# A change to a kernel

A Trainium2 kernel in raw Bass. Each change is traced through the code before it is run; then its result is given, and at the end why.

## The inputs

From the reference program:

~~~python
kernel_name = 'mk_cond_seq_d2_seqx_r8_4e9589'
~~~

The reference program's inputs, by name, type and shape:

~~~text
x: float32 [16, 128, 144]
cond_1152: float32 [16, 144]
L0_cond_w_adaln: float32 [144, 864]
L0_cond_b_adaln: float32 [864]
L0_cond_w_qkv: float32 [144, 432]
L0_cond_b_qkv: float32 [432]
L0_cond_w_proj: float32 [144, 144]
L0_cond_b_proj: float32 [144]
L0_cond_w_gate: float32 [144, 4]
L0_cond_w1: float32 [4, 144, 576]
L0_cond_b1: float32 [4, 576]
L0_cond_w2: float32 [4, 576, 144]
L0_cond_b2: float32 [4, 144]
L1_cond_ln1_w: float32 [144]
L1_cond_ln1_b: float32 [144]
L1_cond_wq: float32 [144, 144]
L1_cond_wk: float32 [144, 144]
L1_cond_wv: float32 [144, 144]
L1_cond_wo: float32 [144, 144]
L1_cond_wo_b: float32 [144]
L1_cond_ln2_w: float32 [144]
L1_cond_ln2_b: float32 [144]
L1_cond_fc1_w: float32 [144, 576]
L1_cond_fc1_b: float32 [576]
L1_cond_fc2_w: float32 [576, 144]
L1_cond_fc2_b: float32 [144]
L1_cond_ada_w: float32 [144, 864]
L1_cond_ada_b: float32 [864]
~~~

## The kernel

This version passes the check below. Parts that the changes do not touch are left out, as marked.

~~~python
from contextlib import ExitStack
import concourse.bass as bass
from concourse import mybir
ALU = mybir.AluOpType
ACT = mybir.ActivationFunctionType
AX = mybir.AxisListType
F32 = mybir.dt.float32
F32R = mybir.dt.float32r
BF16 = mybir.dt.bfloat16
P = 128
BATCH, SEQ, C = 16, 128, 144
HEADS, HD = 16, 9
EXPERTS, HID = 4, 576
SCALE = HD ** -0.5
EPS = (1e-6, 1e-5)
CM = P
CR = C - CM
SLOT = 32
NS = P // SLOT
G = 4
NG = BATCH // G
GT = G * SEQ
PAIRS = 2
HP = HEADS // PAIRS
HB = HP // 2
LEAD = 4
NP = PAIRS * BATCH
GP = PAIRS * G
OW = HD + 1
PARTS = 3
# ... lines 31 to 35 left out
MT0 = EXPERTS * HID // P
MT1 = 5
MSET = (0, 1, 3, 4)
def build(nc, x, cond, w_adaln, b_adaln, w_qkv, b_qkv, w_proj, b_proj, w_gate, w1, b1, w2, b2,
# ... lines 40 to 43 left out
    with ExitStack() as ctx:
# ... lines 45 to 48 left out
        s_pair = ctx.enter_context(nc.psum_tensor("s_pair", [P, 1024], F32))
        st_pair = ctx.enter_context(nc.psum_tensor("st_pair", [P, 1024], F32))
        bank = [s_pair[:, 0:512], s_pair[:, 512:1024], st_pair[:, 0:512], st_pair[:, 512:1024]]
# ... lines 52 to 60 stand in the diff
        stats = sb("stats", [P, G, 6])
        msum, mdif, sq2, mean, vdif, vown = [sb(n, [P, G]) for n in
# ... lines 63 to 71 left out
        r32 = sb("r32", [P, GT])
        hR = sb("hR", [P, GT], F32R)
        a_main = sb("a_main", [P, 4, BATCH])
        b_main = sb("b_main", [P, 4, BATCH])
        a_rest = sb("a_rest", [P, 4, BATCH])
        b_rest = sb("b_rest", [P, 4, BATCH])
        mask = sb("mask", [P, 2])
        lnm = sb("lnm", [P, 4])
        lnr = sb("lnr", [P, 4])
# ... lines 81 to 83 left out
        mod_sb = sb("mod_sb", [BATCH, 2, HALF])
# ... lines 85 to 97 left out
        w1_hi = sb("w1_hi", [P, N0], F32R)
        w1_lo = sb("w1_lo", [P, N0], F32R)
        w1_r = sb("w1_r", [P, N0], F32R)
        f1_hi = sb("f1_hi", [P, N1], F32R)
        f1_lo = sb("f1_lo", [P, N1], F32R)
        f1_r = sb("f1_r", [P, N1], F32R)
        sg = sb("sg", [P, EXPERTS])
        sgr = sb("sgr", [P, EXPERTS])
        wg_hi = sb("wg_hi", [P, EXPERTS], F32R)
        wg_lo = sb("wg_lo", [P, EXPERTS], F32R)
        wg_r = sb("wg_r", [P, EXPERTS], F32R)
        w2_sb = sb("w2_sb", [P, EXPERTS * MT1, C])
# ... lines 110 to 117 left out
        s1 = hid[:, o:o + N0]
        s1r = hid[:, o + N0:o + 2 * N0]
        o += 2 * N0
        sf = hid[:, o:o + N1]
        sfr = hid[:, o + N1:o + 2 * N1]
        parts = sb("parts", [P, 3, G, PARTS, SEQ], BF16)
        resid = sb("resid", [P, GT])
        QA = sb("QA", [P, G, HEADS, SEQ], BF16)
        KA = sb("KA", [P, G, HEADS, SEQ], BF16)
        V = sb("V", [P, 2 * G, HEADS, OW])
        mx = sb("mx", [P, HEADS])
        mp = sb("mp", [P, 2, HEADS], BF16)
        mT = sb("mT", [2 * HEADS, SEQ], BF16)
        pr = sb("pr", [P, 2, HP * SEQ])
# ... lines 132 to 137 stand in the diff
        aTr = sb("aTr", [CR + 1, SEQ])
# ... lines 139 to 142 left out
        beat = sb("beat", [P, EXPERTS, G, EXPERTS])
# ... lines 144 to 150 left out
        cw = sb("cw", [P, G, EXPERTS])
# ... lines 152 to 159 stand in the diff
            proj_mm att_t x_att g_att_ld0 g_att_ld1 g_mlp_ld gate_x cw_b mix_s mod_read
            gl_mm gl_c lg_T gate_s gate_e cw_s b2_s w1_mm gelu w2_mm acc_s acc_g x_mlp
# ... lines 162 to 164 left out
        def need(eng, name, value):
            if isinstance(value, int) and value <= 0:
                return
            eng.wait_ge(s[name], value)
        def xt(t):
# ... lines 170 to 190 stand in the diff
                    if r == -14:
                        late.append(("H_REST", n))
# ... lines 193 to 201 stand in the diff
                        late.append(("G_ATT", (a, 0)))
                    if r == 3:
                        late.append(("G_ATT", (a, 1)))
                else:
# ... lines 206 to 208 left out
                    if r == 1:
                        first.append(("MOMENTS", n))
                    if r in (2, 3):
# ... lines 212 to 234 stand in the diff
                    yield "MAX_T", B0 + b + 1
                yield from first
# ... lines 237 to 249 left out
                if h == 1 and 0 <= b - 1 < BATCH:
# ... lines 251 to 278 stand in the diff
            more, ahead = n + 1 < 4 * NG, n + 2 < 4 * NG
# ... lines 280 to 282 left out
            for m in range(tiles):
# ... lines 284 to 295 left out
                if more and m == (13 if L == 0 else 4):
                    yield "H_REST", n + 1
# ... lines 298 to 310 stand in the diff
                yield "DOWN", (L, g, i)
                yield from start.get(i, ())
# ... lines 313 to 315 left out
        def program():
            for L in range(2):
                yield from prologue(L)
                yield from attention_order(L)
                for g in range(NG):
                    yield from mlp_order(L, g)
        def rows(t):
# ... lines 323 to 328 stand in the diff
            ph, g = phase(n)
            return 2 * (NG * (ph // 2) + g) if ph % 2 == 0 else 2 * NG * (ph // 2 + 1)
        def need_inputs_used(eng, n):
            ph, g = phase(n - 1)
            need(eng, "v_mm", values_before(n))
            if n > 0 and ph % 2:
# ... lines 335 to 341 stand in the diff
        NLN = 16 * (4 + 4 * NS)
# ... lines 343 to 345 left out
        def _(sp):
# ... lines 347 to 358 left out
            for k in range(NS):
                sp.dma_start(sqr[0][SLOT * k:SLOT * k + CR, :], w_qkv[CM:C, :]).then_inc(s["ld_qkv0"], 16)
                sp.dma_start(sqr[0][SLOT * k + CR:SLOT * k + CR + 1, :],
                             b_qkv.unsqueeze(0)).then_inc(s["ld_qkv0"], 16)
            sp.dma_start(xd[:, G:], xv[:, G:]).then_inc(s["ld_x"], 16)
            for L, (w, b) in enumerate(((w_proj, b_proj), (wo, wo_b))):
                sp.dma_start(wo_m[L][:, :], w[0:CM, :]).then_inc(s["ld_wo"], 16)
# ... lines 366 to 372 stand in the diff
                sp.dma_start(lnm[:, i:i + 1], v[0:CM].unsqueeze(1)).then_inc(s["ld_ln"], 16)
# ... lines 374 to 383 stand in the diff
                yield
# ... lines 385 to 462 left out
            def store_gates(L):
                sp.wait_ge(s["gate_c"], 2 * L + 2)
                sp.dma_start(gate_dram[L].rearrange("w b c -> b w c"),
                             mod_sb[:, :, 2 * C:]).then_inc(s["gate_st"], 16)
                need(sp, "gate_st", 16 * (L + 1))
            def store_out(g):
                need(sp, "x_mlp", BATCH + G * (g + 1))
# ... lines 470 to 475 stand in the diff
                    store_parts(*i)
                if what == "LOAD":
                    load_qk(i)
# ... lines 479 to 489 stand in the diff
                    next(late, None)
# ... lines 491 to 493 left out
            sp.wait_ge(s["st_out"], 16 * NG)
        @block.gpsimd
        def _(pool):
            gp = nc.gpsimd
# ... lines 498 to 504 stand in the diff
            gp.memset(lnr[:, 2:3], 1.0)
            gp.memset(lnr[:, 3:4], 0.0).then_inc(s["pooled"], 1)
            pool.wait_ge(s["pooled"], 1)
            for m in (ident, identb):
# ... lines 509 to 556 stand in the diff
                    pool.wait_ge(s["ld_w2"], NW2)
                for j in range(G):
# ... lines 559 to 565 left out
                    gp.tensor_tensor(bw2[:, :, :], bw[:, 0:2, :], bw[:, 2:4, :],
                                     ALU.add).then_inc(s["b2_s"], 1)
                    pool.wait_ge(s["b2_s"], 3 * t + 2)
                    need(pool, "acc_s", 4 * (t - 2) + 1)
# ... lines 570 to 582 stand in the diff
        def _(act):
            sc = nc.scalar
            def h_main(n):
# ... lines 586 to 593 stand in the diff
                    last = sc.activation(h32[:, j * SEQ:(j + 1) * SEQ], PREP[:, j * SEQ:(j + 1) * SEQ],
                                         ACT.Identity, bias=b_main[:, ph, t:t + 1], scale=a_main[:, ph, t:t + 1])
                last.then_inc(s["h_main"], 1)
# ... lines 597 to 605 stand in the diff
                need_inputs_used(act, n)
                act.wait_ge(s["h_main"], n + 1)
                sc.copy(hhi[:, :], h32[:, :]).then_inc(s["h_hi"], 1)
                act.wait_ge(s["h_rest"], n + 1)
                sc.copy(hR[:, :], r32[:, :]).then_inc(s["r_hi"], 1)
            def part_a(a, t, src):
                n = rows(t)
                if t == 0:
                    need(act, "scr_w", 64 * a)
                act.wait_ge(s["qk_mm"], 3 * a + t + 1)
                sc.copy(parts[0:n, t, :, 0, :], by_batch(src, n)).then_inc(s["part_a"], 1)
# ... lines 617 to 623 stand in the diff
                    act.wait_ge(s["pooled"], 4)
                need(act, "pv_mm", GP * (a - 2) + PAIRS * 2 * (k + 1))
                b = G * (a % 2) + 2 * k
                sc.copy(V[:, b:b + 2, :, 0:HD].rearrange("p j h d -> p (j h) d"),
                        src[:, 0:2 * C].rearrange("p (h d) -> p h d", d=HD)).then_inc(s["v_ready"], 1)
# ... lines 629 to 636 left out
            def o_out(B):
                need(act, "pv_mm", PAIRS * (B + 1))
                need(act, "o_T", B)
                sc.copy(osb[:, :], bank[O_BANK[B % 2]][:, :]).then_inc(s["o_ev"], 1)
            def a_out(B):
                o_bank = bank[O_BANK[B % 2]]
                need(act, "a_T", B + 1)
                need(act, "proj_mm", B)
# ... lines 645 to 656 stand in the diff
                    last = sc.copy(w1_r[:, piece(k - 4)], s1r[:, piece(k - 4)])
                elif k == 8:
                    act.wait_ge(s["ld_f1"], 16 * (1 + 2 * NS))
                    sc.copy(f1_hi[:, :], sf)
                    last = sc.copy(wg_hi[:, :], sg[:, :])
                else:
                    sc.copy(wg_r[:, :], sgr[:, :])
                    last = sc.copy(f1_r[:, :], sfr)
                last.then_inc(s["wsplit"], 1)
            def gelu(L, g, m):
# ... lines 667 to 673 stand in the diff
                    sc.activation(hid[:, m * GT:(m + 1) * GT], bank[m % 4][:, :],
                                  ACT.Gelu_apprx_tanh).then_inc(s["gelu"], 1)
# ... lines 676 to 681 left out
                dst = hid[:, m * GT:(m + 1) * GT] if m < 4 else hid4[0:n, :]
                sc.activation(dst, bank[m % 4][0:n, :], ACT.Gelu).then_inc(s["f1_gelu"], 1)
            def logits_out(g):
                act.wait_ge(s["gl_mm"], g + 1)
                need(act, "lg_T", g)
                sc.copy(lgT[:, :], SMALL[0:EXPERTS, :]).then_inc(s["gl_c"], 1)
            act.wait_ge(s["ld_c"], 16)
            sc.activation(c_tmp[:, C:2 * C], c_nat[:, 0:C], ACT.Exp, scale=-1.0).then_inc(s["silu"], 1)
            act.wait_ge(s["cond_T"], 1)
# ... lines 691 to 707 stand in the diff
                    h_rest(i)
# ... lines 709 to 714 left out
                if what == "PV" and i % PAIRS == PAIRS - 1:
# ... lines 716 to 723 stand in the diff
                    gelu(*i)
# ... lines 725 to 730 left out
        def _(dve):
            v = nc.vector
            done = [0]
            def step(ins):
                done[0] += 1
                ins.then_inc(s["mod_done"], 1)
                dve.wait_ge(s["mod_done"], done[0])
            def weights(L):
# ... lines 739 to 741 left out
                for src, dst in ((sq[L], wp32), (sqr[L], wr32)):
# ... lines 743 to 746 left out
                    last = v.tensor_copy(dst[:, 2 * ROWS8:2 * C].rearrange("p (w h) -> p w h", w=2),
# ... lines 748 to 753 left out
                for k in (1, 3):
# ... lines 755 to 757 left out
                    last = v.tensor_tensor(wv_r[L][a:b, :], sqr[L][a:b, 2 * C:3 * C],
# ... lines 759 to 784 stand in the diff
                    dve.wait_ge(s["ld_x0" if g == 0 else "ld_x"], 16)
# ... lines 786 to 790 left out
                for j in range(G):
                    last = v.bn_stats(stats[:, j, :], xt(G * g + j))
# ... lines 793 to 821 left out
            def h_split(n):
# ... lines 823 to 825 left out
                half = slice(2 * SLOT, P)
                v.tensor_tensor(hR[half, :], r32[half, :], hR[half, :].bitcast(F32),
                                ALU.subtract).then_inc(s["h_ready"], 1)
# ... lines 829 to 836 stand in the diff
                dve.wait_ge(s["s_mm"], Pn + 1)
# ... lines 838 to 935 left out
            def setup():
# ... lines 937 to 946 left out
                dve.wait_ge(s["silu"], 1)
                step(v.tensor_scalar(c_tmp[:, 0:C], c_tmp[:, C:2 * C], 1.0, None, ALU.add))
                step(v.reciprocal(c_tmp[:, 2 * C:3 * C], c_tmp[:, 0:C]))
                v.tensor_tensor(c_nat[:, 0:C], c_nat[:, 0:C], c_tmp[:, 2 * C:3 * C],
                                ALU.mult).then_inc(s["silu"], 1)
# ... lines 952 to 959 stand in the diff
                if what == "STATS":
# ... lines 961 to 964 left out
                    norm_apply(*i)
# ... lines 966 to 978 stand in the diff
                    normalise(i)
# ... lines 980 to 992 left out
        def _(pe):
# ... lines 994 to 1033 stand in the diff
                    te.matmul(dst[:, c * C:(c + 1) * C], h32[:, tok], sq[L][:, 2 * C:3 * C], start=True, stop=False)
                    last = te.matmul(dst[:, c * C:(c + 1) * C], hR[:, tok], wv_r[L][:, :], start=False, stop=True)
                last.then_inc(s["v_mm"], 1)
            def scores(Pn):
                B, h = Pn // PAIRS, Pn % PAIRS
# ... lines 1039 to 1044 stand in the diff
                    pe.wait_ge(qk_ld[j], QK_LOADS * (a + 1))
                for i in range(HP):
                    last = te.matmul(s_pair[:, i * SEQ:(i + 1) * SEQ],
                                     QA[0:SROWS, j, HP * h + i, :], KA[0:SROWS, j, HP * h + i, :],
                                     start=True, stop=True)
                last.then_inc(s["s_mm"], 1)
            def scores_T(Pn):
                B, h = Pn // PAIRS, Pn % PAIRS
                j = B % G
                if Pn == 0:
# ... lines 1055 to 1060 stand in the diff
                for i in range(HP):
                    last = te.matmul(st_pair[:, i * SEQ:(i + 1) * SEQ],
                                     KA[0:MROWS, j, HP * h + i, :], QA[0:MROWS, j, HP * h + i, :],
                                     start=True, stop=True)
                last.then_inc(s["st_mm"], 1)
            def weigh(Pn):
                B, h = Pn // PAIRS, Pn % PAIRS
                a, j = B // G, B % G
                pe.wait_ge(s["exp_s"], Pn + 1)
# ... lines 1070 to 1077 stand in the diff
                                     V[:, G * (a % 2) + j, HP * h + i, :], pr[:, Pn % 2, i * SEQ:(i + 1) * SEQ],
                                     start=True, stop=True)
                last.then_inc(s["pv_mm"], 1)
            def out_T(B):
                o_bank = bank[O_BANK[B % 2]]
                pe.wait_ge(s["o_ev"], B + 1)
                for q in range(4):
                    last = te.transpose(o_bank[:, q * SEQ:(q + 1) * SEQ], osb[:, q * SEQ:(q + 1) * SEQ],
                                        ident[:, :])
                last.then_inc(s["o_T"], 1)
# ... lines 1088 to 1093 stand in the diff
                             mp[:, :, :].rearrange("p s h -> p (s h)"), identb[:, :]).then_inc(s["mt_mm"], 1)
            def att_T(B):
# ... lines 1096 to 1106 left out
                          stop=True).then_inc(s["proj_mm"], 1)
            def modulation(L, half):
# ... lines 1109 to 1130 stand in the diff
                te.transpose(SMALL[:, 0:BATCH], c_nat[:, 0:CM], ident[0:BATCH, 0:BATCH])
                te.transpose(SMALL[0:CR + 1, BATCH:2 * BATCH], c_nat[:, CM:C + 1],
# ... lines 1133 to 1142 stand in the diff
                    need(pe, "h_ready", NG * (2 * L + 1) + g + 1)
                    need(pe, "split_s", WPIECES)
# ... lines 1145 to 1149 left out
                hi, lo, rest = (w1_hi, w1_lo, w1_r) if L == 0 else (f1_hi, f1_lo, f1_r)
                last = product(bank[m % 4][0:n, :], hi, lo, rest, slice(m * P, m * P + n))
# ... lines 1152 to 1193 left out
            for what, i in program():
# ... lines 1195 to 1213 left out
                    att_T(i)
# ... lines 1215 to 1224 stand in the diff
                    logits(i)
# ... lines 1226 to 1239 left out
def kernel(**inputs):
# ... lines 1241 to 1245 left out
    for name in _INS:
        a = np.ascontiguousarray(inputs[name])
        arrays[f"in_{name}"] = a
        args.append(nc.dram_tensor(f"in_{name}", a.shape, mybir.dt.from_np(a.dtype),
# ... lines 1250 to 1253 left out
~~~

## The check

Each version is built for the chip and then run in the instruction-level simulator with its race detector on. The run must end, and the outputs must be finite and agree with the reference within bounds. A version can fail by a data race, a semaphore race, a deadlock, NaN or inf, wrong values, a read of memory that it has not written, or a refusal by the build. The simulator fills memory that was never written with NaN and refuses most reads of bytes that still belong to an earlier tile.

## Change 1, to the kernel above

~~~diff
--- before.py
+++ after.py
@@ -52,9 +52,10 @@
         bank += [ctx.enter_context(nc.psum_tensor(f"bank{i}", [P, 512], F32))[:, :] for i in range(4, 8)]
         O_BANK, PREP, SMALL = (4, 5), bank[6], bank[7]
         HALF = 3 * C
-        MOD_BANK = (bank[0][:, 0:P], PREP[:, 0:P])
-        MODT_BANK = ((bank[1], bank[2]), (PREP, PREP))
-        START_BANK = (PREP, bank[1], bank[2])
+        MOD_BANK = (bank[0][:, 0:P], SMALL[:, P:2 * P])
+        MODT_BANK = ((bank[1], bank[2]), (bank[2], bank[3]))
+        QK_BANK = ((PREP, bank[1], bank[2]), (PREP, bank[4], bank[5]), (PREP,) * 3, (PREP,) * 3)
+        V_BANK = ((PREP, bank[3]),) + ((PREP, PREP),) * 3
         xs = sb("xs", [P, BATCH * C])
         ident = sb("ident", [P, P])
         identb = sb("identb", [P, P], BF16)
@@ -132,6 +133,7 @@
         neg_one = pr[0:2, 0, :].bitcast(BF16)
         osb = sb("osb", [P, 512])
         wp32, wr32 = resid[:, 0:2 * C], osb[:, 0:2 * C]
+        first_resid = (resid, osb, pr[:, 1, 0:GT])
         rinv = sb("rinv", [P, HEADS])
         an = sb("an", [P, C + 1])
         aT = sb("aT", [P, SEQ])
@@ -152,8 +154,8 @@
         bw2 = sb("bw2", [P, 2, C])
         bias2 = sb("bias2", [P, 2, C])
         acc = sb("acc", [P, C])
-        names = """ld_x0 ld_x ld_c ld_ada0 ld_ada1 ld_ln ld_qkv0 ld_qkv1 ld_wo ld_w1 ld_f1 ld_w2
-            zeroed pooled neg_st silu cond_T cond_c mod_mm mod_done gate_c gate_st wsplit qk_weights split_s
+        names = """ld_x0 ld_x ld_c ld_ada0 ld_ada1 ld_ln ld_qkv0 ld_qkv1 ld_wo ld_s1 ld_w1 ld_f1 ld_w2
+            zeroed pooled neg_st silu cond_T cond_c mod_mm mod_T mod_done gate_c gate_st wsplit qk_weights split_s
             stats_s sums_s vars_s aggr_s rstd_s normed T_done h_main h_hi h_rest r_hi h_ready
             qk_mm part_a part_r part_b part_c scr_w v_mm v_ready
             s_mm max_s msplit mt_mm mt_c m_ld st_mm exp_s pv_mm o_ev o_T rinv_s an_s a_T a_c
@@ -170,21 +172,23 @@
             return xs[:, t * C:(t + 1) * C]
         def prep_order(L, p):
             n0, a0 = 2 * NG * L, NG * L
-            first, mid, late = [], [], []
+            pre, first, mid, late = [], [], [], []
             for i in range(1, G + 2):
                 n, a = n0 + i, a0 + i
                 if i < NG:
                     r = p - GP * i
-                    if r in (-20, -16):
-                        first.append(("APPLY", (n, (0, 1) if r == -20 else (2, 3))))
-                    if r == -23:
+                    if r == (-23 if i > 2 else -19):
                         first.append(("STATS", n))
-                    if r == -22:
+                    if r == (-22 if i > 2 else -18):
                         first.append(("MOMENTS", n))
+                    if r == (-20 if i > 2 else -17):
+                        first.append(("APPLY", (n, (0, 1))))
+                    if r == -16:
+                        first.append(("APPLY", (n, (2, 3))))
                     if -10 <= r <= -8:
                         first.append(("STORE", (a, r + 10)))
                     if -11 <= r <= -9:
-                        first.append(("PART_R", (a, r + 11)))
+                        pre.append(("PART_R", (a, r + 11)))
                         mid.append(("PART_B", (a, r + 11)))
                     if r == -15:
                         late.append(("H_MAIN", n))
@@ -193,9 +197,9 @@
                     if r == -13:
                         late.append(("H_SPLIT", n))
                     if -12 <= r <= -10:
-                        late.append(("QK", (a, r + 12, False)))
+                        late.append(("QK", (a, r + 12)))
                     if r in (-9, -8):
-                        late.append(("V", (a, r + 9, False)))
+                        late.append(("V", (a, r + 9)))
                     if -7 <= r <= -1 and r % 2:
                         late.append(("LOAD", G * a + (r + 7) // 2))
                     if r == -1:
@@ -212,23 +216,30 @@
                         first.append(("APPLY", (n, (0, 1) if r == 2 else (2, 3))))
                     if i == NG and r in (4, 5, 6):
                         late.append((("H_MAIN", "H_REST", "H_SPLIT")[r - 4], n))
+            if p == -2:
+                late.append(("LOAD", G * a0 + 3))
+            if p == 0:
+                late += [("G_ATT", (a0, 0)), ("G_ATT", (a0, 1))]
             if L == 0:
+                if p == -4:
+                    late += [("MODT", (1, 0)), ("MODT", (1, 1))]
+                if p == 2:
+                    late.append(("GATES", 1))
                 if p >= 0:
                     late.append(("LATE", None))
-                if 14 <= p < 24:
-                    mid.append(("ROUND_W", p - 14))
-                if 16 <= p < 26:
-                    late.append(("SPLIT_W", p - 16))
-                if p in (18, 19, 20):
-                    late.append(("MOD", p - 18))
+                if 13 <= p < 19:
+                    mid.append(("ROUND_W", p - 9))
+                if 15 <= p < 26:
+                    late.append(("SPLIT_W", p - 11))
             if p == NP - 2:
                 late.append(("G_MLP", NG * L))
-            return first, mid, late
+            return pre, first, mid, late
         def attention_order(L):
             B0, P0 = BATCH * L, NP * L
             for p in range(-LEAD, NP + 3):
                 b, h = p // PAIRS, p % PAIRS
-                first, mid, late = prep_order(L, p)
+                pre, first, mid, late = prep_order(L, p)
+                yield from pre
                 if p + LEAD < NP:
                     yield "MAX", P0 + p + LEAD
                 if h == 0 and 0 <= b + 1 < BATCH:
@@ -251,28 +262,38 @@
                     yield "ATT_T", B0 + b - 1
         UP_EARLY = 4
         def prologue(L):
-            n0, a0 = 2 * NG * L, NG * L
-            if L == 0:
-                for t in range(3):
-                    yield "QK", (0, t, True)
-                    yield "PART_R", (0, t)
-                    yield "PART_B", (0, t)
-                    yield "STORE", (0, t)
-                yield "STATS", 1
-                yield "MOMENTS", 1
-                yield "V", (0, 0, True)
-                yield "V", (0, 1, True)
-                for B in range(G):
-                    yield "LOAD", B
-                yield "APPLY", (1, (0, 1, 2, 3))
-            if L == 0:
-                yield "H_MAIN", 1
-                yield "H_REST", 1
-            yield "G_ATT", (a0, 0)
-            yield "G_ATT", (a0, 1)
-            yield "H_SPLIT", n0 + 1
-            yield "STATS", n0 + 2
-            yield "MOMENTS", n0 + 2
+            if L == 1:
+                return
+            yield "STATS", 1
+            yield "MOMENTS", 1
+            yield "QK", (0, 0)
+            yield "QK", (0, 1)
+            yield "PART_R", (0, 0)
+            yield "APPLY", (1, (0,))
+            yield "PART_B", (0, 0)
+            yield "STORE", (0, 0)
+            yield "QK", (0, 2)
+            yield "PART_R", (0, 1)
+            yield "APPLY", (1, (1,))
+            yield "PART_B", (0, 1)
+            yield "STORE", (0, 1)
+            yield "PART_R", (0, 2)
+            yield "APPLY", (1, (2, 3))
+            yield "PART_B", (0, 2)
+            yield "STORE", (0, 2)
+            yield "MODT", (0, 1)
+            yield "V", (0, 0)
+            yield "V", (0, 1)
+            for B in range(3):
+                yield "LOAD", B
+            yield "H_MAIN", 1
+            for k in range(4):
+                yield "ROUND_W", k
+                yield "SPLIT_W", k
+            yield "MOD", (1, 0)
+            yield "H_REST", 1
+            yield "H_SPLIT", 1
+            yield "MOD", (1, 1)
         def mlp_order(L, g):
             n = NG * (2 * L + 1) + g
             to_attention = L == 0 and g == NG - 1
@@ -298,13 +319,13 @@
             if more:
                 yield "H_SPLIT", n + 1
             a = NG
-            start = {0: [("QK", (a, 0, True))],
-                     1: [("PART_R", (a, 0)), ("PART_B", (a, 0)), ("STORE", (a, 0)), ("QK", (a, 1, True))],
-                     2: [("PART_R", (a, 1)), ("PART_B", (a, 1)), ("STORE", (a, 1)), ("QK", (a, 2, True))],
-                     3: [("PART_R", (a, 2)), ("PART_B", (a, 2)), ("STORE", (a, 2)), ("V", (a, 0, True))],
-                     4: [("V", (a, 1, True))],
-                     5: [("H_MAIN", n + 2)] + [("LOAD", G * a + j) for j in range(G)],
-                     6: [("H_REST", n + 2)]} if to_attention else {}
+            start = {0: [("QK", (a, t)) for t in range(3)]
+                     + [("PART_R", (a, 0)), ("PART_B", (a, 0)), ("STORE", (a, 0))],
+                     1: [("PART_R", (a, 1)), ("PART_B", (a, 1)), ("STORE", (a, 1)),
+                         ("PART_R", (a, 2)), ("PART_B", (a, 2)), ("STORE", (a, 2)), ("V", (a, 0)), ("V", (a, 1))],
+                     4: [("LOAD", G * a + j) for j in range(3)] + [("H_MAIN", n + 2)],
+                     5: [("H_REST", n + 2)],
+                     6: [("H_SPLIT", n + 2)]} if to_attention else {}
             norm = {0: [("STATS", n + 2)], 1: [("MOMENTS", n + 2)], 2: [("APPLY", (n + 2, (0, 1)))],
                     3: [("APPLY", (n + 2, (2, 3)))]} if ahead else {}
             for i in range(G * (2 - L)):
@@ -323,6 +344,8 @@
             return P if t > 0 else 2 * HEADS
         def by_batch(tile, n):
             return tile[0:n, :].rearrange("c (j t) -> c j t", j=G)
+        def resid_of(a, t):
+            return first_resid[t] if a % NG == 0 else resid
         def phase(n):
             return n // NG, n % NG
         def values_before(n):
@@ -335,7 +358,7 @@
                 need(eng, *(("w1_mm", MT0 * (g + 1)) if ph == 1 else ("f1_mm", MT1 * (g + 1))))
         def piece(k):
             return slice(k * HID, (k + 1) * HID)
-        WPIECES, MOD_STEPS = 18, 3
+        WPIECES = 15
         NADA = 16 * 3
         QK_LOADS = 16 * (1 + PARTS)
         NW2 = 16 * (2 * EXPERTS + 4)
@@ -366,7 +389,9 @@
                 sp.dma_start(wo_r[L][0:CR, :], w[CM:C, :]).then_inc(s["ld_wo"], 16)
                 sp.dma_start(wo_r[L][CR:CR + 1, :], b.unsqueeze(0)).then_inc(s["ld_wo"], 16)
             load_ada(1, ada_w, ada_b)
-            need(sp, "pooled", 1)
+            w1_c = w1.rearrange("e c h -> c e h")
+            sp.dma_start(s1.rearrange("p (e h) -> p e h", e=EXPERTS), w1_c[0:CM]).then_inc(s["ld_s1"], 16)
+            need(sp, "pooled", 3)
             sp.dma_start(KA[SROWS:MROWS, :, :, :].rearrange("p j h t -> p j (h t)"),
                          neg_one.unsqueeze(1).to_broadcast([2, G, HEADS * SEQ])).then_inc(s["neg_st"], 16)
             for i, v in enumerate((ln1_w, ln1_b, ln2_w, ln2_b)):
@@ -374,10 +399,7 @@
                 for k in range(NS):
                     sp.dma_start(lnr[SLOT * k:SLOT * k + CR, i:i + 1],
                                  v[CM:C].unsqueeze(1)).then_inc(s["ld_ln"], 16)
-            w1_c = w1.rearrange("e c h -> c e h")
             def late_loads():
-                sp.dma_start(s1.rearrange("p (e h) -> p e h", e=EXPERTS), w1_c[0:CM]).then_inc(s["ld_w1"], 16)
-                yield
                 sp.dma_start(sg[:, :], w_gate[0:CM, :]).then_inc(s["ld_w1"], 16)
                 yield
                 sp.dma_start(sf, fc1_w[0:CM, :]).then_inc(s["ld_f1"], 16)
@@ -470,6 +492,7 @@
                 t = G * g
                 sp.dma_start(out.rearrange("b p c -> p b c")[:, t:t + G, :],
                              xs[:, t * C:(t + G) * C].rearrange("p (b c) -> p b c", c=C)).then_inc(s["st_out"], 16)
+            store_gates(0)
             late = late_loads()
             for what, i in program():
                 if what == "STORE":
@@ -479,11 +502,9 @@
                 if what == "MAX_T":
                     store_max(i)
                 if what == "G_ATT":
-                    if i == (0, 0):
-                        store_gates(0)
                     load_gate_att(*i)
-                if what == "MOD" and i == 2:
-                    store_gates(1)
+                if what == "GATES":
+                    store_gates(i)
                 if what == "G_MLP":
                     load_gate_mlp(i)
                 if what == "LATE":
@@ -498,7 +519,6 @@
             gp.memset(ident[:, :], 0.0)
             gp.memset(identb[:, :], 0.0)
             gp.memset(xr[:, :, :, :], 0.0)
-            gp.memset(neg_one, -1.0)
             gp.memset(minus_half[:, :], -0.5)
             gp.memset(lnr[:, 0:1], 1.0)
             gp.memset(lnr[:, 1:2], 0.0)
@@ -509,48 +529,16 @@
                 gp.affine_select(out=m[:, :], in_=m[:, :], compare_op=ALU.not_equal, fill=1.0, base=0,
                                  pattern=[[-1, P]], channel_multiplier=1)
             gp.memset(xr[:, :, :, CR:CR + 1], 1.0).then_inc(s["pooled"], 1)
-            gp.memset(V[:, :, :, :], 0.0).then_inc(s["pooled"], 1)
-            pool.wait_ge(s["pooled"], 3)
             gp.memset(V[:, :, :, HD:HD + 1], 1.0)
-            gp.memset(sgr[:, :], 0.0)
-            gp.memset(beat[:, :, :, :], 0.0)
-            gp.memset(s1r, 0.0)
-            gp.memset(sfr, 0.0)
-            gp.memset(w2_sb[:, MT1 - 1:MT1 + 1, :], 0.0)
-            gp.memset(w2_sb[:, 3 * MT1 - 1:3 * MT1 + 1, :], 0.0)
-            gp.memset(an[:, C:C + 1], 1.0).then_inc(s["pooled"], 1)
-            pieces, powers = [0], [0]
-            def split_piece(rest, src):
-                gp.tensor_tensor(rest, src[0], src[1].bitcast(F32), ALU.subtract).then_inc(s["split_s"], 1)
-                pieces[0] += 1
-                pool.wait_ge(s["split_s"], pieces[0])
-            def split_weights(k):
-                pool.wait_ge(s["wsplit"], k + 1)
-                pool.wait_ge(s["rstd_s"], powers[0])
-                if k < 4:
-                    split_piece(w1_lo[:, piece(k)], (s1[:, piece(k)], w1_hi[:, piece(k)]))
-                elif k < 8:
-                    for a in (SLOT, 3 * SLOT):
-                        rest = w1_r[a:a + SLOT, piece(k - 4)]
-                        split_piece(rest, (s1r[a:a + SLOT, piece(k - 4)], rest))
-                elif k == 8:
-                    split_piece(f1_lo[:, :], (sf, f1_hi[:, :]))
-                    split_piece(wg_lo[:, :], (sg[:, :], wg_hi[:, :]))
-                else:
-                    for a in (SLOT, 3 * SLOT):
-                        rest = wg_r[a:a + SLOT, :]
-                        split_piece(rest, (sgr[a:a + SLOT, :], rest))
-                        rest = f1_r[a:a + SLOT, :]
-                        split_piece(rest, (sfr[a:a + SLOT, :], rest))
+            pool.wait_ge(s["pooled"], 2)
             def inverse_deviation(n):
                 pool.wait_ge(s["aggr_s"], n + 1)
                 gp.tensor_tensor(rstd[:, :], var_eps[:, :], minus_half[:, :],
                                  ALU.pow).then_inc(s["rstd_s"], 1)
-                powers[0] = n + 1
             def part_c(a, t):
                 n = rows(t)
                 pool.wait_ge(s["part_b"], 3 * a + t + 1)
-                gp.tensor_tensor(parts[0:n, t, :, 2, :], by_batch(resid, n), parts[0:n, t, :, 1, :],
+                gp.tensor_tensor(parts[0:n, t, :, 2, :], by_batch(resid_of(a, t), n), parts[0:n, t, :, 1, :],
                                  ALU.subtract).then_inc(s["part_c"], 1)
             def expert_bias(g):
                 if g == 0:
@@ -570,13 +558,21 @@
                     gp.tensor_tensor(bias2[:, j % 2, :], bw2[:, 0, :], bw2[:, 1, :],
                                      ALU.add).then_inc(s["b2_s"], 1)
             inverse_deviation(0)
+            pool.wait_ge(s["rstd_s"], 1)
+            gp.memset(neg_one, -1.0).then_inc(s["pooled"], 1)
+            pool.wait_ge(s["pooled"], 3)
+            gp.memset(sgr[:, :], 0.0)
+            gp.memset(beat[:, :, :, :], 0.0)
+            gp.memset(s1r, 0.0)
+            gp.memset(sfr, 0.0)
+            gp.memset(w2_sb[:, MT1 - 1:MT1 + 1, :], 0.0)
+            gp.memset(w2_sb[:, 3 * MT1 - 1:3 * MT1 + 1, :], 0.0)
+            gp.memset(an[:, C:C + 1], 1.0).then_inc(s["pooled"], 1)
             for what, i in program():
                 if what == "MOMENTS":
                     inverse_deviation(i)
                 if what == "PART_B":
                     part_c(*i)
-                if what == "SPLIT_W":
-                    split_weights(i)
                 if what == "MIX":
                     expert_bias(i)
         @block.scalar
@@ -586,8 +582,8 @@
                 ph, g = phase(n)
                 need(act, "v_mm", values_before(n))
                 need(act, "h_ready", n)
-                if n == 0:
-                    act.wait_ge(s["mod_read"], 1)
+                if g == 0:
+                    act.wait_ge(s["mod_read"], ph + 1)
                 need(act, "T_done", 2 * n + 1)
                 for j in range(G):
                     t = G * g + j
@@ -597,9 +593,10 @@
             def h_rest(n):
                 ph, g = phase(n)
                 need(act, "T_done", 2 * n + 2)
+                src = bank[3] if n == 0 else PREP
                 for j in range(G):
                     t = G * g + j
-                    last = sc.activation(r32[:, j * SEQ:(j + 1) * SEQ], PREP[:, j * SEQ:(j + 1) * SEQ],
+                    last = sc.activation(r32[:, j * SEQ:(j + 1) * SEQ], src[:, j * SEQ:(j + 1) * SEQ],
                                          ACT.Identity, bias=b_rest[:, ph, t:t + 1], scale=a_rest[:, ph, t:t + 1])
                 last.then_inc(s["h_rest"], 1)
             def h_round(n):
@@ -617,7 +614,7 @@
             def part_b(a, t):
                 n = rows(t)
                 act.wait_ge(s["part_r"], 3 * a + t + 1)
-                sc.copy(parts[0:n, t, :, 1, :], by_batch(resid, n)).then_inc(s["part_b"], 1)
+                sc.copy(parts[0:n, t, :, 1, :], by_batch(resid_of(a, t), n)).then_inc(s["part_b"], 1)
             def v_out(a, k, src):
                 act.wait_ge(s["v_mm"], 2 * a + k + 1)
                 if a == 0 and k == 0:
@@ -645,12 +642,14 @@
                 sc.copy(aT[:, :], o_bank[:, 0:SEQ])
                 sc.copy(aTr[:, :], o_bank[0:CR + 1, SEQ:2 * SEQ]).then_inc(s["a_c"], 1)
             def mod_out(L, half):
-                act.wait_ge(s["mod_mm"], 3 * L + half + 1)
+                act.wait_ge(s["mod_mm"], 2 * L + half + 1)
                 need(act, "gate_st", 16 * L)
                 sc.copy(mod_sb[:, half, :], MODT_BANK[L][half][0:BATCH, 0:HALF]).then_inc(s["gate_c"], 1)
             def round_weights(k):
                 if k == 0:
-                    act.wait_ge(s["ld_w1"], 16 * (2 + 3 * NS))
+                    act.wait_ge(s["ld_s1"], 16)
+                if k == 4:
+                    act.wait_ge(s["ld_w1"], 16 * (1 + 3 * NS))
                 if k < 4:
                     last = sc.copy(w1_hi[:, piece(k)], s1[:, piece(k)])
                 elif k < 8:
@@ -667,7 +666,7 @@
                 if L == 0:
                     if g == 0 and m == 0:
                         act.wait_ge(s["split_s"], WPIECES)
-                        act.wait_ge(s["mod_mm"], 6)
+                        act.wait_ge(s["mod_mm"], 4)
                     if m == 0:
                         need(act, "w2_mm", 8 * g)
                     act.wait_ge(s["w1_mm"], MT0 * g + m + 1)
@@ -691,17 +690,17 @@
             sc.copy(cT[:, :], SMALL[:, 0:BATCH])
             sc.copy(cTr[:, :], SMALL[0:CR + 1, BATCH:2 * BATCH]).then_inc(s["cond_c"], 1)
             mod_out(0, 0)
-            mod_out(0, 1)
             h_main(0)
             h_rest(0)
             h_round(0)
+            mod_out(0, 1)
             for what, i in program():
                 if what == "QK":
-                    part_a(*i[0:2], START_BANK[i[1]] if i[2] else PREP)
+                    part_a(*i, QK_BANK[i[0] % NG][i[1]])
                 if what == "PART_B":
                     part_b(*i)
                 if what == "V":
-                    v_out(*i[0:2], bank[3] if i[2] and i[1] == 1 else PREP)
+                    v_out(*i, V_BANK[i[0] % NG][i[1]])
                 if what == "H_MAIN":
                     h_main(i)
                 if what == "H_REST":
@@ -716,8 +715,8 @@
                     o_out(i // PAIRS)
                 if what == "ATT_T":
                     a_out(i)
-                if what == "MOD" and i < 2:
-                    mod_out(1, i)
+                if what == "MOD":
+                    mod_out(*i)
                 if what == "ROUND_W":
                     round_weights(i)
                 if what == "UP":
@@ -759,26 +758,46 @@
                                            wv_r[L][a:b, :].bitcast(F32), ALU.subtract)
                 last.then_inc(s["qk_weights"], 1)
                 dve.wait_ge(s["qk_weights"], L + 1)
-            def modulation(L):
-                dve.wait_ge(s["mod_mm"], 3 * L + 3)
+            def modulation(L, i):
+                dve.wait_ge(s["mod_T"], 2 * L + 2 if L == 1 else i + 1)
                 if L == 1:
                     dve.wait_ge(s["ld_ln"], NLN)
-                bk = MOD_BANK[L]
-                for i in range(2):
-                    ph = 2 * L + i
-                    sh, scl = bk[:, 32 * i:32 * i + 16], bk[:, 32 * i + 16:32 * i + 32]
-                    shr, sclr = bk[:, 64 + 32 * i:80 + 32 * i], bk[:, 80 + 32 * i:96 + 32 * i]
-                    v.tensor_scalar(a_main[:, ph, :], scl, 1.0, None, ALU.add)
-                    v.tensor_copy(b_main[:, ph, :], sh)
-                    v.tensor_scalar(a_rest[:, ph, :], sclr, mask[:, 0:1], mask[:, 1:2], ALU.mult, ALU.add)
-                    step(v.tensor_scalar(b_rest[:, ph, :], shr, mask[:, 0:1], None, ALU.mult))
-                    if L == 1:
-                        for a, b, ln in ((a_main, b_main, lnm), (a_rest, b_rest, lnr)):
-                            step(v.scalar_tensor_tensor(b[:, ph, :], a[:, ph, :], ln[:, 2 * i + 1:2 * i + 2],
-                                                        b[:, ph, :], ALU.mult, ALU.add))
-                            step(v.tensor_scalar(a[:, ph, :], a[:, ph, :], ln[:, 2 * i:2 * i + 1], None,
-                                                 ALU.mult))
+                bk, ph = MOD_BANK[L], 2 * L + i
+                sh, scl = bk[:, 32 * i:32 * i + 16], bk[:, 32 * i + 16:32 * i + 32]
+                shr, sclr = bk[:, 64 + 32 * i:80 + 32 * i], bk[:, 80 + 32 * i:96 + 32 * i]
+                v.tensor_scalar(a_main[:, ph, :], scl, 1.0, None, ALU.add)
+                v.tensor_copy(b_main[:, ph, :], sh)
+                v.tensor_scalar(a_rest[:, ph, :], sclr, mask[:, 0:1], mask[:, 1:2], ALU.mult, ALU.add)
+                step(v.tensor_scalar(b_rest[:, ph, :], shr, mask[:, 0:1], None, ALU.mult))
+                if L == 1:
+                    for a, b, ln in ((a_main, b_main, lnm), (a_rest, b_rest, lnr)):
+                        step(v.scalar_tensor_tensor(b[:, ph, :], a[:, ph, :], ln[:, 2 * i + 1:2 * i + 2],
+                                                    b[:, ph, :], ALU.mult, ALU.add))
+                        step(v.tensor_scalar(a[:, ph, :], a[:, ph, :], ln[:, 2 * i:2 * i + 1], None,
+                                             ALU.mult))
                 v.memset(lmax[0:BATCH, 0:1], 0.0).then_inc(s["mod_read"], 1)
+            def split_weights(k):
+                if k < 4:
+                    dve.wait_ge(s["wsplit"], k + 1)
+                    last = v.tensor_tensor(w1_lo[:, piece(k)], s1[:, piece(k)], w1_hi[:, piece(k)].bitcast(F32),
+                                           ALU.subtract)
+                elif k < 12:
+                    m, a = (k - 4) // 2, SLOT * (2 * (k % 2) + 1)
+                    dve.wait_ge(s["wsplit"], m + 5)
+                    rest = w1_r[a:a + SLOT, piece(m)]
+                    last = v.tensor_tensor(rest, s1r[a:a + SLOT, piece(m)], rest.bitcast(F32), ALU.subtract)
+                elif k == 12:
+                    dve.wait_ge(s["wsplit"], 9)
+                    v.tensor_tensor(wg_lo[:, :], sg[:, :], wg_hi[:, :].bitcast(F32), ALU.subtract)
+                    last = v.tensor_tensor(f1_lo[:, :], sf, f1_hi[:, :].bitcast(F32), ALU.subtract)
+                else:
+                    a = SLOT * (2 * (k - 13) + 1)
+                    dve.wait_ge(s["wsplit"], 10)
+                    rest = wg_r[a:a + SLOT, :]
+                    v.tensor_tensor(rest, sgr[a:a + SLOT, :], rest.bitcast(F32), ALU.subtract)
+                    rest = f1_r[a:a + SLOT, :]
+                    last = v.tensor_tensor(rest, sfr[a:a + SLOT, :], rest.bitcast(F32), ALU.subtract)
+                last.then_inc(s["split_s"], 1)
             def batch_stats(n):
                 ph, g = phase(n)
                 if ph == 0:
@@ -829,8 +848,11 @@
             def part_r(a, t, src):
                 n = rows(t)
                 dve.wait_ge(s["part_a"], 3 * a + t + 1)
-                need(dve, "part_c", 3 * a + t)
-                v.tensor_tensor(by_batch(resid, n), by_batch(src, n), parts[0:n, t, :, 0, :],
+                if a % NG == 0 and t > 0:
+                    need(dve, *(("o_T", BATCH * (a // NG)) if t == 1 else ("pv_mm", NP * (a // NG))))
+                else:
+                    need(dve, "part_c", 3 * a + t)
+                v.tensor_tensor(by_batch(resid_of(a, t), n), by_batch(src, n), parts[0:n, t, :, 0, :],
                                 ALU.subtract).then_inc(s["part_r"], 1)
             def row_max(Pn):
                 B, h = Pn // PAIRS, Pn % PAIRS
@@ -952,8 +974,8 @@
                 batch_stats(0)
                 moments(0)
                 norm_apply(0, range(G))
+                modulation(0, 0)
                 weights(0)
-                modulation(0)
                 h_split(0)
             setup()
             for what, i in program():
@@ -966,13 +988,15 @@
                 if what == "H_SPLIT":
                     h_split(i)
                 if what == "PART_R":
-                    part_r(*i, START_BANK[i[1]] if i[0] % NG == 0 else PREP)
+                    part_r(*i, QK_BANK[i[0] % NG][i[1]])
                 if what == "MAX":
                     row_max(i)
                     if i % PAIRS == PAIRS - 1:
                         max_split(i // PAIRS)
-                if what == "MOD" and i == MOD_STEPS - 1:
-                    modulation(1)
+                if what == "MODT":
+                    modulation(*i)
+                if what == "SPLIT_W":
+                    split_weights(i)
                 if what == "WEIGHTS":
                     weights(i)
                 if what == "OUT_T":
@@ -994,40 +1018,41 @@
             te = nc.tensor
             def transposes(n, rest):
                 if rest:
-                    pe.wait_ge(s["h_main"], n + 1)
+                    need(pe, "h_main", n + 1 if n > 0 else 0)
                 else:
                     need(pe, "h_rest", n)
                     need(pe, "v_ready", values_before(n))
-                    if n == NG:
-                        need(pe, "mod_read", 2)
                     need(pe, "normed", 4 * (n + 1))
+                dst = bank[3] if rest and n == 0 else PREP
                 for j in range(G):
                     src = xr[:, j, :, :].rearrange("p s c -> p (s c)") if rest else xn[:, j, :]
-                    last = te.transpose(PREP[:, j * SEQ:(j + 1) * SEQ], src, ident[:, :])
+                    last = te.transpose(dst[:, j * SEQ:(j + 1) * SEQ], src, ident[:, :])
                 last.then_inc(s["T_done"], 1)
             def product(dst, hi, lo, rest, cols):
                 te.matmul(dst, lo[:, cols], hhi[:, :], start=True, stop=False)
                 te.matmul(dst, hi[:, cols], hlo[:, :], start=False, stop=False)
                 te.matmul(dst, rest[:, cols], hR[:, :], start=False, stop=False)
                 return te.matmul(dst, hi[:, cols], hhi[:, :], start=False, stop=True)
-            def qk(a, t, start):
-                L = a // NG
+            def qk(a, t):
+                L, dst = a // NG, QK_BANK[a % NG][t]
                 if t == 0:
                     pe.wait_ge(s["h_ready"], 2 * NG * L + a % NG + 1)
                     pe.wait_ge(s["qk_weights"], L + 1)
-                    if start and L == 1:
-                        need(pe, "gelu", MT0 * NG)
-                if not start:
+                if a == NG and t == 1:
+                    need(pe, "gelu", MT0 * NG)
+                if a == NG + 1 and t == 1:
+                    need(pe, "acc_s", 4 * BATCH)
+                if a == 0 and t == 2:
+                    pe.wait_ge(s["gate_c"], 2)
+                if a % NG > 1:
                     need(pe, "part_r", 3 * a + t)
-                dst = START_BANK[t] if start else PREP
                 cols = slice((t - 1) * ROWS8, t * ROWS8) if t > 0 else slice(2 * ROWS8, 2 * C)
                 product(dst[0:rows(t), :], wqk_hi[L], wqk_lo[L], wqk_r[L], cols).then_inc(s["qk_mm"], 1)
-            def values(a, k, start):
-                L = a // NG
-                need(pe, "part_r", 3 * a + (1 if start else 3))
-                if k == 1 and not start:
+            def values(a, k):
+                L, dst = a // NG, V_BANK[a % NG][k]
+                need(pe, "part_r", 3 * a + (1 if a % NG < 2 else 3))
+                if k == 1 and a % NG > 0:
                     pe.wait_ge(s["v_ready"], 2 * a + 1)
-                dst = bank[3] if start and k == 1 else PREP
                 for c in range(2):
                     j = 2 * k + c
                     tok = slice(j * SEQ, (j + 1) * SEQ)
@@ -1039,6 +1064,7 @@
                 a, j = B // G, B % G
                 need(pe, "max_s", Pn)
                 if Pn % NP == 0:
+                    pe.wait_ge(s["mod_read"], 2)
                     pe.wait_ge(s["part_r"], 3 * a + 3)
                     need(pe, "gelu", MT0 * NG * (a // NG))
                 if h == 0:
@@ -1055,6 +1081,7 @@
                     need(pe, "neg_st", 16)
                 if Pn % NP == 0:
                     need(pe, "v_ready", 2 * NG * (Pn // NP) + 2)
+                    need(pe, "gate_c", 4)
                 need(pe, "exp_s", Pn)
                 if h == 0:
                     need(pe, "m_ld", 16 * (B + 1))
@@ -1070,8 +1097,8 @@
                 if h == 0:
                     need(pe, "att_t", B - 1)
                     pe.wait_ge(s["v_ready"], 2 * a + j // 2 + 1)
-                    if B == BATCH:
-                        need(pe, "acc_s", 4 * BATCH)
+                    if B % BATCH == 0:
+                        need(pe, "part_r", 3 * a + 6)
                 for i in range(HP):
                     c, q = i % NS, PAIRS * h + i // NS
                     last = te.matmul(bank[O_BANK[B % 2]][SLOT * c:SLOT * c + OW, q * SEQ:(q + 1) * SEQ],
@@ -1088,6 +1115,8 @@
             def max_T(B):
                 pe.wait_ge(s["msplit"], 2 * B + 2)
                 need(pe, "mt_c", B)
+                if B == 0:
+                    pe.wait_ge(s["mod_read"], 4)
                 if B == BATCH:
                     need(pe, "gate_s", 4 * NG)
                 te.transpose(SMALL[0:2 * HEADS, 0:SEQ // 2].bitcast(BF16),
@@ -1109,22 +1138,21 @@
                 if half == 0:
                     pe.wait_ge(s[f"ld_ada{L}"], NADA)
                 dst, cols = MODT_BANK[L][half][0:BATCH, 0:HALF], slice(half * HALF, (half + 1) * HALF)
-                if L == 1 and half == 1:
-                    need(pe, "gate_c", 3)
+                if L == 1:
+                    need(pe, *(("part_r", 3) if half == 0 else ("v_ready", 2)))
                 te.matmul(dst, cT[:, :], ada_m[L][:, cols], start=True, stop=False)
                 te.matmul(dst, cTr[:, :], ada_r[L][:, cols], start=False, stop=True).then_inc(s["mod_mm"], 1)
-            def modulation_T(L):
-                pe.wait_ge(s["gate_c"], 2 * L + 2)
+            def modulation_T(L, half):
+                pe.wait_ge(s["gate_c"], 2 * L + half + 1)
                 bk, eye = MOD_BANK[L], ident[0:BATCH, 0:BATCH]
-                for i, k in enumerate(MSET):
-                    src = mod_sb[:, k // 3, :]
-                    at = k % 3 * C
-                    te.transpose(bk[:, 16 * i:16 * i + 16], src[:, at:at + CM], eye)
-                    rest = src[:, at + CM:at + CM + SLOT]
+                for i in (2 * half, 2 * half + 1):
+                    at = MSET[i] % 3 * C
+                    te.transpose(bk[:, 16 * i:16 * i + 16], mod_sb[:, half, at:at + CM], eye)
+                    rest = mod_sb[:, half, at + CM:at + CM + SLOT]
                     for n in range(NS):
                         last = te.matmul(bk[SLOT * n:SLOT * (n + 1), 64 + 16 * i:80 + 16 * i], rest, eye,
                                          start=True, stop=True)
-                last.then_inc(s["mod_mm"], 1)
+                last.then_inc(s["mod_T"], 1)
             def setup():
                 pe.wait_ge(s["pooled"], 2)
                 pe.wait_ge(s["silu"], 2)
@@ -1133,10 +1161,10 @@
                              ident[0:BATCH, 0:BATCH]).then_inc(s["cond_T"], 1)
                 pe.wait_ge(s["cond_c"], 1)
                 modulation(0, 0)
+                modulation_T(0, 0)
+                transposes(0, False)
+                transposes(0, True)
                 modulation(0, 1)
-                transposes(0, False)
-                modulation_T(0)
-                transposes(0, True)
             def up(L, g, m):
                 count, done, tiles = ("w1_mm", "gelu", MT0) if L == 0 else ("f1_mm", "f1_gelu", MT1)
                 if m == 0:
@@ -1215,10 +1243,9 @@
                 if what == "PROJ":
                     project(i)
                 if what == "MOD":
-                    if i < 2:
-                        modulation(1, i)
-                    else:
-                        modulation_T(1)
+                    modulation(*i)
+                if what == "MODT":
+                    modulation_T(*i)
                 if what == "UP":
                     up(*i)
                 if what == "LOGITS":
~~~

### Trace

1. Hunks, in order.
- Banks: MOD_BANK[1] moves to SMALL columns 128:256, MODT_BANK[1] to banks 2 and 3. QK_BANK and V_BANK tables replace START_BANK.
- `first_resid = (resid, osb, pr[:, 1, 0:GT])`.
- Semaphores `ld_s1` and `mod_T` are added.
- prep_order, prologue and the `start` table are rescheduled. PART_R goes into `pre`.
- WPIECES goes from 18 to 15.
- SP: s1 loads early, `pooled` wait goes 1 to 3, store_gates(0) precedes the program, GATES is new.
- Pool: full V memset removed, neg_one moved, splits removed.
- ACT: h_rest(0) reads bank 3, mod_out and ROUND_W waits change.
- DVE: modulation per half, split_weights, part_r waits.
- PE: transposes, qk, values, scores, weigh, max_T, modulation.

2. `pooled` counts: lnr 1, xr 2, neg_one 3, an 4. neg_one follows `pool.wait_ge(s["rstd_s"], 1)`, so pooled 3 needs aggr_s 1 from DVE. SP stops at pooled 3. Does DVE need a later SP load? It needs ld_c, x0, ada0 and qkv0, whose printed issues precede that point. DVE setup lines 937 to 946 are left out; no printed wait closes a cycle.

3. Is V read without its zero fill? v_out writes `V[:, b:b+2, :, 0:HD]`, 2 × 16 × 9 = 288 elements, and the memset writes column HD. Groups a = 0 and 1 fill all eight entries, and weigh waits v_ready 2a + j//2 + 1. ACT waits pooled 4 first, issued after the column memset. Every byte read is written.

4. Setup chain. PE: modulation(0,0) gives mod_mm 1, ACT mod_out gives gate_c 1, modulation_T(0,0) gives mod_T 1, DVE gives mod_read 1, h_main(0) runs. The PE rest transposes go to bank 3 without waiting for h_main; ACT reads that same bank. modulation(0,1) then gives mod_mm 2, and ACT after h_round(0) gives gate_c 2. SP store_gates(0) needs just that. No cycle.

5. First trip of QK. qk(0,0) writes PREP after h_ready 1, which follows h_main(0). Bank 1 was read by mod_out(0,0), earlier on ACT. Bank 2 for t = 2: `pe.wait_ge(s["gate_c"], 2)`. V(0,1) goes to bank 3 after part_r 1, hence after h_rest(0). All ordered.

6. MODT(0,1) writes bank 0; its DVE reader modulation(0,0) precedes h_split(0), and PE already waited h_ready 1. scores(0) overwrites bank 0 after `mod_read` 2 and bank 1 after part_r 3. MOD(1,0) reuses bank 2 after part_r 3, MOD(1,1) bank 3 after v_ready 2. scores_T(0) waits gate_c 4, so the ACT reads of banks 2 and 3 are over. The PSUM collision rule of the Trainium skill's PSUM page (two engines on one bank and quadrant at once) is met.

7. SMALL: modulation_T(1) runs at p = -4 and DVE waits mod_T 2·1+2 = 4 for both halves. PE issues both consecutively. max_T(0), at p = -2, waits mod_read 4, and four increments exist. mod_sb half 0 is overwritten after gate_st 16 and mod_mm 3, so its old readers are done.

8. Group 1: QK at p = -4, -3, -2 in PREP, 4, 5; PART_R at p = -3, -2, -1. V(1,0) needs part_r 4, so PREP is free. Could weigh(0) overwrite banks 4 and 5 too soon? It waits part_r 3·0+6 = 6. For layer 1, qk(5,1) waits acc_s 64 = 4·16 and weigh(16) waits part_r 18. The rows that weigh does not write hold finite q/k values; whether a zero fill is unordered with qk(1,1) rests on left-out lines.

9. first_resid: part_r(0,1) writes osb, part_r(0,2) pr half 1. osb was weights(0)'s scratch on the same DVE. Can o_out(0) overwrite osb before part_c(0,1)? part_r(1,0) takes the else branch and waits part_c 3; weigh(0) waits part_r 6, so o_out follows. pr half 1 is next written by exp of pair 1. scores(0) needs qk_ld, loaded after the stores that follow part_c; exp follows scores. Layer 1: part_r(4,1) waits o_T 16, part_r(4,2) waits pv_mm 32. Closed by counts.

10. Normalisation: i = 2 gives STATS at p = -3, MOMENTS -2, APPLY -1 and 0, H_MAIN 1. i = 3 gives STATS 1, MOMENTS 2, APPLY 4 and 8. rstd is never replaced before its last APPLY. n = 1 is covered by the prologue with js (0,), (1,), (2,3), four entries. n = 9 comes from mlp_order: APPLY at i = 2, 3, H_MAIN 4, H_REST 5, H_SPLIT 6. qk(5,0) waits h_ready 10, given by that split.

11. Weights. ROUND_W 0..3 in the prologue, 4..9 at p = 13..18. SPLIT_W 4..14 at p = 15..25. k = 4 waits wsplit 5, k = 11 waits 8, k = 12 waits 9, k = 13 and 14 wait 10; fifteen increments equal WPIECES. Slices 32:64 and 96:128 start both inputs in one quadrant. ld_w1 loses one load: 1 + 3·NS. Round 8 now waits ld_f1 at p = 17 instead of 22. Is it issued by then? The LATE yields are left out; s1's yield disappeared, which moves every load one earlier. Nothing printed shows it too late.

12. s1 now loads early into hid. The offset before it is left out; s1r beside it was already zeroed early. Each layer's LOAD j = 3 moves to p = -2, after STORE (a0+1, 0) on SP. Could that store overwrite its source? In the old steady state STORE of a+1 sits at r = -2 and LOAD of the last batch at r = -1, the same order, so the old schedule already carried that order; scores for batch 3 begin at p = 2, after it.

13. Layer 1 start: qk(4,0) uses PREP after h_ready 9; qk(4,1) waits gelu MT0·4 before bank 1. V(4,1) in bank 3 follows on PE. h_main(8) waits mod_read 3, of 4. G_ATT at p = 0 precedes the first projection; GATES at p = 2 waits gate_c 4, reached in the prologue.

14. No printed line fails. The riskiest new access is osb and pr as first residuals, closed by part_c 3 in part_r(1,0) and part_r 6 in weigh. Remaining doubt is in the left-out loads and DVE setup, where a hang or a race would be likeliest. The forecast is a pass.

Verdict before the run: it passes the check (chance of passing: 77 in 100).

### Result

The version passed the check. It also gave the right result on a Trainium2 chip.

## Why change 1 passed

A near version failed with a data race:

~~~text
PsumBankConflict: PSUM bank conflict (core 0): PE WRITE(s_pair) and the earlier DVE READ(s_pair) both use PSUM bank 0, partitions 0-31, and nothing orders them: the earlier instruction is DVE instruction #84 and engine PE is only synchronized with DVE instructions through #80.
Prior Instruction I-2019 : DVE TensorScalarPtr out=[dt.float32@b_rest_set+16:[[64, 128], [1, 16]]] in=[dt.float32@s_pair_set+96:[[1024, 128], [1, 16]], dt.float32@mask_set:[[2, 128], [1, 1]]] op0=AluOpType.mult reverse0=False op1=AluOpType.bypass reverse1=False apply_transpose=False is_tensor_scalar_addr=False is_scalar_tensor_tensor=False is_tensor_tensor_scan=False negate_second_output=False  update:S[mod_done]++1
[cut]
~~~

From that version to this one:

~~~diff
--- before.py
+++ after.py
@@ -760,5 +760,5 @@
                 dve.wait_ge(s["qk_weights"], L + 1)
             def modulation(L, i):
-                dve.wait_ge(s["mod_T"], 2 * L + i + 1)
+                dve.wait_ge(s["mod_T"], 2 * L + 2 if L == 1 else i + 1)
                 if L == 1:
                     dve.wait_ge(s["ld_ln"], NLN)
@@ -1065,4 +1065,5 @@
                 need(pe, "max_s", Pn)
                 if Pn % NP == 0:
+                    pe.wait_ge(s["mod_read"], 2)
                     pe.wait_ge(s["part_r"], 3 * a + 3)
                     need(pe, "gelu", MT0 * NG * (a // NG))
@@ -1115,4 +1116,6 @@
                 pe.wait_ge(s["msplit"], 2 * B + 2)
                 need(pe, "mt_c", B)
+                if B == 0:
+                    pe.wait_ge(s["mod_read"], 4)
                 if B == BATCH:
                     need(pe, "gate_s", 4 * NG)
~~~

The likeliest break was bank 0. After change 1, `modulation_T(0, 1)` writes the second half of the first layer's modulation there, and `MODT (0, 1)` has DVE read it back in the prologue. `scores(0)` then writes `s_pair`, whose first half is bank 0. The line that orders the two is `pe.wait_ge(s["mod_read"], 2)` in `scores`: `mod_read` rises on the memset that ends each `modulation(L, i)` on DVE, and the `step` before it has already waited for the last read of the bank.

The near version lacked that line. Its message names a PE write of `s_pair` in bank 0 against DVE instruction #84, a read at `s_pair_set+96` into `b_rest_set+16`; that is `shr` with i = 1 (64 + 32), so `b_rest` of ph 1. PE was synchronized with DVE only through #80.

The other two hunks guard SMALL: `max_T(0)` waits `mod_read` 4, and DVE waits `mod_T` 4 before reading either half of layer 1. What those two lines alone prevent is not run separately. The rule, that two engines must not meet unordered in one bank and quadrant, comes from the message and the PSUM page.

The trace in hindsight. The forecast was right. Step 6 decided it, naming bank 0 and `mod_read` 2; step 7 closed SMALL by `mod_read` 4 and `mod_T` 4.

Step 13 holds: `mod_read` 3 of 4 is the increment that ends `modulation(1, 0)`, and it orders `h_main(8)`.

Step 14 misjudges the risk in "The riskiest new access is osb and pr as first residuals": the near version broke at bank 0.

Step 2 is false in "whose printed issues precede that point" for `ld_c`, `ld_x0` and `ld_ada0`: their issues are not printed, only those of `ld_qkv0` in the loop over `NS` are. Step 8 writes weigh(16) for batch 16; `weigh` takes the pair, so the wait for `part_r` 18 stands in `weigh(32)`.

Steps 2, 8, 11 and 12 rested partly on left-out lines (DVE setup, zero fill, `LATE` yields, the hid offset), and step 12 leaned on the old schedule. The pass settles these doubts for the simulator; the chip run gave the right result.

To carry over. When a PSUM operand moves to a bank that another stage later overwrites, find the overwriting instruction and check that its engine waits for a count raised after the last read of the last half.
